# A change to a kernel

A Trainium2 kernel in raw Bass. Each change is traced through the code before it is run; then its result is given, and at the end why.

## The inputs

From the reference program:

~~~python
kernel_name = 'mk_cond_resid_d2_seqx_r2_80887e'
_drawn_inputs = setup_inputs
def setup_inputs(seed: int=0):
    np.random.seed(seed)
    _w = jnp.asarray
    def _rec_inputs():
        import jax
        import jax.numpy as jnp
        _rk = jax.random.key(seed)
        x = 0.5 + 0.2887 * jax.random.normal(jax.random.fold_in(_rk, 1), (2, 2048, 512), jnp.float32)
        _lenS = 2048 - jax.random.randint(jax.random.fold_in(_rk, 7), (2,), 0, max(1, 2048 // 4) + 1, jnp.int32)
        _lenS2 = 2048 - jax.random.randint(jax.random.fold_in(_rk, 8), (2,), 0, max(1, 2048 // 4) + 1, jnp.int32)
        condB_zX = jax.random.uniform(jax.random.fold_in(_rk, 11), (2,), jnp.float32, 0.0, 0.983423)
        condB_zY = jax.random.uniform(jax.random.fold_in(_rk, 12), (2,), jnp.float32, 0.0, 0.979075)
        condB_zR = jax.random.uniform(jax.random.fold_in(_rk, 13), (2,), jnp.float32, 0.0, 0.9968)
        itok_B_0_2 = jax.random.randint(jax.random.fold_in(_rk, 14), (2,), 0, 3, jnp.int32)
        return (x, condB_zX, condB_zY, condB_zR, itok_B_0_2)
    x, condB_zX, condB_zY, condB_zR, itok_B_0_2 = _rec_inputs()
    def _L0_cond_setup():
        import jax, jax.numpy as jnp
        import numpy as np
        key = jax.random.key(seed)
        k1, k2, k3, k4 = jax.random.split(key, 4)
        B, H, W = (64, 512, 512)
        return {'y': jax.random.uniform(k1, (B, H, W), dtype=jnp.float32), 'zX': jax.random.uniform(k2, (B, 1), dtype=jnp.float32), 'zY': jax.random.uniform(k3, (B, 1), dtype=jnp.float32), 'zR': jax.random.uniform(k4, (B, 1), dtype=jnp.float32), 'dx': 1, 'dy': 1}
    _L0_cond_all = _L0_cond_setup()
    _L0_cond_in = {k: v for k, v in _L0_cond_all.items() if k in ()}
    del _L0_cond_all
    def _L1_cond_setup():
        import jax, jax.numpy as jnp
        import numpy as np
        NEG_INF = -1e+30
        key = jax.random.key(seed)
        k1, k2, k3, k4, k5 = jax.random.split(key, 5)
        B, S, D, A = (16, 512, 512, 128)
        hidden = jax.random.normal(k1, (B, S, D), dtype=jnp.float32)
        W1 = jax.random.normal(k2, (D, A), dtype=jnp.float32) / np.sqrt(D)
        b1 = jax.random.normal(k3, (A,), dtype=jnp.float32) * 0.01
        v = jax.random.normal(k4, (A,), dtype=jnp.float32) / np.sqrt(A)
        prompt_type_ids = jax.random.randint(k5, (B,), 0, 3, dtype=jnp.int32)
        return {'hidden': hidden, 'W1': W1, 'b1': b1, 'v': v, 'prompt_type_ids': prompt_type_ids}
    _L1_cond_all = _L1_cond_setup()
    _L1_cond_in = {k: v for k, v in _L1_cond_all.items() if k in ('W1', 'b1', 'v')}
    del _L1_cond_all
    return {'x': x, 'condB_zX': condB_zX, 'condB_zY': condB_zY, 'condB_zR': condB_zR, 'itok_B_0_2': itok_B_0_2, 'L1_cond_W1': _L1_cond_in['W1'], 'L1_cond_b1': _L1_cond_in['b1'], 'L1_cond_v': _L1_cond_in['v']}
def setup_inputs(seed=0):
    import zlib
    import numpy as np
    out = dict(_drawn_inputs(seed))
    spreads = {}
    factors = {}
    for name, (base, spread) in spreads.items():
        noise = np.random.default_rng([zlib.crc32(name.encode()), seed]).standard_normal(out[name].shape)
        drawn = base * np.exp(spread * noise) if base else spread * noise
        out[name] = jnp.asarray(drawn.astype(out[name].dtype))
    for name, factor in factors.items():
        out[name] = (out[name] * factor).astype(out[name].dtype)
    return out
~~~

## The kernel

This version passes the check below. Parts that the changes do not touch are left out, as marked.

~~~python
from contextlib import ExitStack
import concourse.bass as bass
from concourse import mybir
NB = 2
S = 2048
D = 512
A = 128
P = 128
DC = D // P
R = P - 2
KG = 8
GB = 4
FULL = 2 * KG
REST = S - FULL * R
HALF = P // 2
PAIRS = NB * KG + 1
LAST = NB * FULL
TILES = LAST + 1
BIG = 1.0e30
V_MAX = 20.0
CLAMP = 80.0
XS = 4
OS = 6
ORDER = (0, 2, 1, 3)
ASIDE = (3, 5, 6, 7, 9, 10, 11, 13, 14, 15)
def build(nc, x, zX, zY, zR, itok, W1, b1, v, out):
    f32, i32 = mybir.dt.float32, mybir.dt.int32
    ALU, ACT = mybir.AluOpType, mybir.ActivationFunctionType
    ctx = ExitStack()
    with ctx:
        def sb(name, shape, dt=f32):
            return ctx.enter_context(nc.sbuf_tensor(name, shape, dt))
        def pb(name, shape):
            return ctx.enter_context(nc.psum_tensor(name, shape, f32))
        def sem(name):
            return ctx.enter_context(nc.semaphore(name))
        X1 = sb("X1", [P, TILES, D])
        xin = sb("xin", [P, XS, 2, D])
        XT = sb("XT", [P, S])[:, :]
        lr = sb("lr", [P, 3, 2, D])
        sq = sb("sq", [P, 3, 2, D])
        x1T = sb("x1T", [P, 2, DC, GB * P])
        outs = sb("outs", [P, OS, D])
# ... lines 44 to 47 left out
        ident = sb("ident", [P, P])
        offd = sb("offd", [P, P])
        tri = sb("tri", [P, 3, P])
        maskT = sb("maskT", [P, 2, P])
        triC = sb("triC", [P, 2, P])
        onesC = sb("onesC", [P, 3, P])
        scl = sb("scl", [P, 2])
        bia = sb("bia", [P, 2])
        W1s = sb("W1s", [P, DC, A])
        vb = sb("vb", [A, 2])
        zrow = sb("zrow", [1, 3, NB])
        vabs = sb("vabs", [A, 1])
        z = sb("z", [P, 3, 3])
        cdia = sb("cdia", [P, 3])
        nzR = sb("nzR", [P, 3])
# ... lines 63 to 88 left out
        near = ab[:, 0:2, :].rearrange("p s (q h d) -> p s q h d", q=2, h=2)
# ... lines 90 to 93 left out
        xps = pb("xps", [P, 2, D])
        tps = pb("tps", [P, 2, D])
        U = pb("U", [P, 2, D])
        hps = pb("hps", [P, D])
        sps = pb("sps", [P, D])
        LC, LN = 64, 128
        unit = hTz[0:1, :]
        rows = M4[0:1, 1, 0:2, :]
        zall, col, total, tall = sps[:, 256:262], U[:, 1, 0:2], sps[:, 264:265], sps[:, 265:267]
        s_x = [[sem(f"s_x_slot{k}_{h}") for h in range(2)] for k in range(XS)]
        s_small = sem("s_small")
        s_ti = sem("s_ti")
        s_w = sem("s_w")
        s_rows = sem("s_rows")
        s_zall = sem("s_zall")
        s_col = sem("s_col")
        s_vb = sem("s_vb")
        s_tf = sem("s_tf")
        s_tok = sem("s_tok")
        s_set = sem("s_set")
        s_z = sem("s_z")
        s_one = sem("s_one")
        s_con = sem("s_con")
        s_pat = sem("s_pat")
        s_msk = sem("s_msk")
        s_pool = sem("s_pool")
        s_tri = sem("s_tri")
        s_vabs = sem("s_vabs")
        s_v1 = sem("s_v1")
        s_bia = sem("s_bia")
        s_fast = sem("s_fast")
        s_sq = sem("s_sq")
        s_lr = sem("s_lr")
        s_A = sem("s_A")
        s_near = [sem(f"s_near_slot{k}") for k in range(2)]
        s_u = sem("s_u")
        s_ux = sem("s_ux")
        s_ud = sem("s_ud")
        s_sqd = sem("s_sqd")
        s_vert = sem("s_vert")
        s_ev = sem("s_ev")
        s_T = sem("s_T")
        s_xT = sem("s_xT")
        s_h = sem("s_h")
        s_hT = sem("s_hT")
        s_hz = sem("s_hz")
# ... lines 140 to 151 left out
        s_o = sem("s_o")
        s_store = [sem(f"s_store{k}") for k in range(OS)]
# ... lines 154 to 160 left out
        def tiles_of(p):
            return (2 * p,) if p == PAIRS - 1 else (2 * p, 2 * p + 1)
        def kind(p):
            return 2 if p == PAIRS - 1 else p % 2
        def group(k):
            return tuple(range(GB * k, GB * k + GB))
        def in_order(j):
            return LAST if j == LAST else GB * (j // GB) + ORDER[j % GB]
        def place(i):
            k, b = divmod(i, GB)
            return b // 2, R * (2 * k + b % 2)
        def bank(j):
            if j < LAST - 2:
                return U[:, j % 2, :]
            return tps[:, 0, :] if j == LAST else xps[:, j % 2, :]
        def carried(j):
            i = in_order(j)
            n, r = place(i)
            if r == R * (FULL - 1):
                return HALF * n, LAST
            return 0, i + 1 if i % 2 == 0 else i + GB - 1
        def aside(p):
            return sum(q <= p for q in ASIDE)
        def inside(p):
            return p + 1 - aside(p)
        def home(p):
            return U if p in (1, 3) else xps
        def gone(p):
            return {1: 0, 2: 1, 3: 2, 4: 3}.get(p, p)
        def loads_of(p, h):
            if p == PAIRS - 1:
                return 4 if h == 0 else 0
            return 3 if p < NB and h == 0 else 1
        def loaded(p, h):
            return 16 * sum(loads_of(q, h) for q in range(p % XS, p + 1, XS))
        def near_loaded(p):
            return 16 * sum(5 if q < NB else 4 for q in ASIDE if q <= p and (aside(q) - aside(p)) % 2 == 0)
        def stored(q):
            return 16 * (len(range(q, TILES, OS)) + (1 if LAST % OS == q else 0))
        @block.sync
        def _(sp):
            def load(p):
                to = xin[:, p % XS, :, :]
                if p >= XS:
                    q = p - XS
                    sp.wait_ge(s_lr, q + 1)
                    if q in ASIDE:
                        sp.wait_ge(s_ux, aside(q))
                    else:
                        sp.wait_ge(s_sq, inside(q))
                        sp.wait_ge(s_A, inside(q))
                if p == PAIRS - 1:
                    for n in range(NB):
                        at = HALF * n
                        sp.dma_start(to[at:at + REST + 1, 0, :], x[n, S - REST - 1:S, :]).then_inc(s_x[p % XS][0], 16)
                        sp.dma_start(to[at + REST + 1:at + REST + 2, 0, :], x[n, S - 2:S - 1, :]).then_inc(s_x[p % XS][0], 16)
                    return
                for h, i in enumerate(tiles_of(p)):
                    n, r = place(i)
                    if r == 0:
                        sp.dma_start(to[2:P, h, :], x[n, 1:P - 1, :]).then_inc(s_x[p % XS][h], 16)
                        sp.dma_start(to[0:1, h, :], x[n, 1:2, :]).then_inc(s_x[p % XS][h], 16)
                        sp.dma_start(to[1:2, h, :], x[n, 0:1, :]).then_inc(s_x[p % XS][h], 16)
                    else:
                        sp.dma_start(to[:, h, :], x[n, r - 1:r - 1 + P, :]).then_inc(s_x[p % XS][h], 16)
                if p in ASIDE:
                    m = aside(p)
                    if m > 2:
                        sp.wait_ge(s_ud, m - 2)
                    for h, i in enumerate(tiles_of(p)):
                        n, r = place(i)
                        for q in range(2):
                            at = r - 2 + 2 * q
                            sp.dma_start(near[:, m % 2, q, h, :], x[n, at:at + P, :]).then_inc(s_near[m % 2], 16)
            def store(j):
                i = in_order(j)
                src = outs[:, j % OS, :]
                sp.wait_ge(s_o, j + 1)
                if i == LAST:
                    for n in range(NB):
                        at = HALF * n + 1
                        sp.dma_start(out[n, S - REST:S, :], src[at:at + REST, :]).then_inc(s_store[j % OS], 16)
                else:
                    n, r = place(i)
                    sp.dma_start(out[n, r:r + R, :], src[1:R + 1, :]).then_inc(s_store[j % OS], 16)
            load(0)
            load(1)
            load(2)
            sp.dma_start(W1s[:, :, :], W1.rearrange("(p c) a -> p c a", c=DC)).then_inc(s_w, 16)
            for p in range(3, 2 * XS - 1):
                load(p)
            for k in range(KG):
                j = GB * (k - 1)
                for h in range(2):
                    if 2 * k + 2 * XS - 1 + h < PAIRS:
                        load(2 * k + 2 * XS - 1 + h)
                    if k >= 1:
                        store(j + 2 * h)
                        store(j + 2 * h + 1)
            for j in range(GB * (KG - 1), LAST):
                store(j)
            store(LAST)
            for q in range(OS):
                sp.wait_ge(s_store[q], stored(q))
        def x_there(eng, p, h):
            eng.wait_ge(s_x[p % XS][h], loaded(p, h))
        @block.scalar
        def _(act):
            for q, zz in enumerate((zX, zY, zR)):
                act.dma_start(zrow[:, q, :], zz.rearrange("(o n) -> o n", o=1)).then_inc(s_small, 16)
            act.dma_start(rows[:, 0, :], v.rearrange("(o a) -> o a", o=1)).then_inc(s_rows, 16)
            act.dma_start(rows[:, 1, :], b1.rearrange("(o a) -> o a", o=1)).then_inc(s_rows, 16)
            act.dma_start(ti[:, :], itok.rearrange("(o n) -> o n", o=1)).then_inc(s_ti, 16)
            act.wait_ge(s_one, 1)
            nc.scalar.activation(spare[:, :], one[:, :], ACT.Exp)
            def squared(p):
                w = len(tiles_of(p))
                for h in range(w):
                    x_there(act, p, h)
                if p >= 3:
                    act.wait_ge(s_ev, p - 2)
                nc.scalar.activation(sq[:, p % 3, 0:w, :], xin[:, p % XS, 0:w, :], ACT.Square).then_inc(s_sq, 1)
            def factor_of_x(p):
                n = kind(p)
                for h in range(2):
                    x_there(act, p, h)
                act.wait_ge(s_ev, gone(p))
                act.wait_ge(s_tri, 2)
                nc.scalar.activation(home(p)[:, :, :], xin[:, p % XS, :, :], ACT.Identity,
                                     bias=cdia[:, n:n + 1], scale=nzR[:, n:n + 1]).then_inc(s_u, 1)
            def keep_x1T(i):
                k = i // GB
                b = i - GB * k
                act.wait_ge(s_T, i + 1)
                if k >= 2:
                    act.wait_ge(s_h, k)
                nc.scalar.activation(x1T[:, k % 2, :, b * P:(b + 1) * P],
                                     tps[:, i % 2, :].rearrange("p (c t) -> p c t", c=DC), ACT.Copy).then_inc(s_xT, 1)
            def tanh(k):
                act.wait_ge(s_h, k + 2)
                if k >= 1:
                    act.wait_ge(s_s, k)
                if k == 0:
                    act.wait_ge(s_vb, 1)
                nc.scalar.activation(hT[:, :], hps[:, :], ACT.Tanh, bias=vb[:, 1:2]).then_inc(s_hT, 1)
            def tanh_last():
                act.wait_ge(s_hz, 1)
                nc.scalar.activation(hTz[:, :], xps[:, 0, 0:P], ACT.Tanh, bias=vb[:, 1:2]).then_inc(s_hzT, 1)
            def exp(k):
                i = GB * k
                act.wait_ge(s_s, k + 1)
                if k == 0:
                    act.wait_ge(s_bia, 2)
                nc.scalar.activation(e[:, i:i + GB], sps[:, i:i + GB], ACT.Exp,
                                     bias=bia[:, 0:1], scale=scl[:, 0:1]).then_inc(s_e, 1)
            def exp_last():
                act.wait_ge(s_s, KG)
                nc.scalar.activation(e[:, LAST:TILES], sps[:, LAST:TILES], ACT.Exp,
                                     bias=bia[:, 1:2], scale=scl[:, 1:2]).then_inc(s_e, 1)
            def weights(k):
                act.wait_ge(s_e, k + 1)
                if k >= 2:
                    act.wait_ge(s_U, GB * (k - 1))
                if k == 0:
                    act.wait_ge(s_msk, 2)
                for m in range(GB):
                    i = in_order(GB * k + m)
                    nc.scalar.activation(M4[:, k % 2, i - GB * k, :], maskT[:, 0, :], ACT.Copy, scale=e[:, i:i + 1]).then_inc(s_M, 1)
            def weights_last():
                act.wait_ge(s_e, KG + 1)
                nc.scalar.activation(Mz[:, :], maskT[:, 1, :], ACT.Copy, scale=e[:, LAST:TILES]).then_inc(s_M, 1)
            def carry(j):
                at, to = carried(j)
                act.wait_ge(s_U, j + 1)
                act.wait_ge(s_T, to + 1)
                nc.scalar.activation(X1[at:at + 1, to, :], bank(j)[0:1, :], ACT.Copy).then_inc(s_cz, 1)
            def columns():
                act.wait_ge(s_col, 1)
                nc.scalar.activation(vb[:, :], col, ACT.Copy).then_inc(s_vb, 1)
                nc.scalar.activation(vabs[:, :], col[:, 0:1], ACT.Abs).then_inc(s_vabs, 1)
                act.wait_ge(s_ti, 16)
                nc.scalar.activation(tfrow[:, :], ti[:, :], ACT.Copy).then_inc(s_tf, 1)
            columns()
            squared(0)
            squared(1)
            squared(2)
            for i in (0, 1):
                keep_x1T(i)
            factor_of_x(3)
            for i in (2, 3):
                keep_x1T(i)
            squared(4)
            for k in range(KG):
# ... lines 354 to 381 left out
                    carry(j + 2)
                    carry(j + 3)
                weights(k)
            weights_last()
            for j in range(GB * (KG - 1), LAST):
                carry(j)
            act.wait_ge(s_fast, 1)
            short = act.value_load(fasti[0:1, 0:1])
            with act.If(short == 0):
                for n in range(NB):
                    act.wait_ge(s_arg[n], 1)
                    nc.scalar.activation(ab[:, :, :], ab[:, :, :], ACT.Exp).then_inc(s_exp[n], 1)
                    for q, w in enumerate((w0, w1, w2)):
                        act.wait_ge(s_arg[n], 2)
                        nc.scalar.activation(w, w, ACT.Exp).then_inc(s_exp[n], 1)
                    for q in range(OS):
                        act.wait_ge(s_store[q], stored(q))
                    for c in range(DC):
                        act.wait_ge(s_nat[n], c + 1)
# ... lines 401 to 404 left out
                        at = HALF * n + 1
                        act.dma_start(out[n, S - REST:S, cols], natm[at:at + REST, :]).then_inc(s_gst[n], 16)
                    act.wait_ge(s_gst[n], 48 * DC)
            with act.Else():
                act.nop()
        @block.gpsimd
        def _(pool):
            seq = [0]
            def link(ins):
                seq[0] += 1
                ins.then_inc(s_pool, 1)
                pool.wait_ge(s_pool, seq[0])
            def left_right(p):
                w = len(tiles_of(p))
                src, to = xin[:, p % XS, 0:w, :], lr[:, p % 3, 0:w, :]
                for h in range(w):
                    x_there(pool, p, h)
                if p >= 3:
                    pool.wait_ge(s_ev, p - 2)
                pool.tensor_tensor(to[:, :, 0:D:D - 1], src[:, :, 1:D - 1:D - 3], src[:, :, 1:D - 1:D - 3], ALU.add)
                pool.tensor_tensor(to[:, :, 1:D - 1], src[:, :, 0:D - 2], src[:, :, 2:D], ALU.add).then_inc(s_lr, 1)
            def above_below(p):
                m = aside(p)
                pool.wait_ge(s_near[m % 2], near_loaded(p))
                pool.wait_ge(s_ev, p - 2)
                pool.tensor_tensor(sq[:, p % 3, :, :], near[:, m % 2, 0, :, :], near[:, m % 2, 1, :, :], ALU.add).then_inc(s_ud, 1)
            def local(p):
                left_right(p)
                if p in ASIDE:
                    above_below(p)
            pool.memset(one[:, :], 1.0).then_inc(s_one, 1)
            pool.memset(unit, 1.0).then_inc(s_one, 1)
            link(pool.memset(scl[:, 0:1], 1.0))
            link(pool.affine_select(out=scl[:, 0:1], in_=scl[:, 0:1], compare_op=ALU.is_ge, fill=0.0, base=R,
# ... lines 439 to 447 left out
            for side in (1, -1):
                link(pool.affine_select(out=offd[:, :], in_=offd[:, :], compare_op=ALU.not_equal, fill=1.0, base=side,
                                        pattern=[[-1, P]], channel_multiplier=1))
            pool.nop().then_inc(s_con, 1)
            pool.wait_ge(s_set, 3)
            for q in range(2):
# ... lines 454 to 460 left out
            link(pool.memset(maskT[0:1, 0, 0:1], 1.0))
            pool.nop().then_inc(s_msk, 1)
            def sums(k):
                for h in range(2):
                    pool.wait_ge(s_e, k + 1)
                    pool.wait_ge(s_cs, 2 * k + h + 1)
                    q = 2 * k + h
                    pool.tensor_tensor(cs[:, :, q + 1], cs[:, :, q], e[:, GB * k + h:GB * k + h + 3:2], ALU.add).then_inc(s_cs, 1)
            for p in range(5):
                local(p)
            for k in range(KG):
                if 2 * k + 5 < PAIRS:
                    local(2 * k + 5)
                sums(k)
                if 2 * k + 6 < PAIRS:
                    local(2 * k + 6)
        @block.vector
        def _(dve):
            vec = nc.vector
            def chain(s):
                seq = [0]
                def link(ins):
                    seq[0] += 1
                    ins.then_inc(s, 1)
                    dve.wait_ge(s, seq[0])
                return link
            link = chain(s_dve)
            glink = [chain(s) for s in s_dg]
            def settings():
                vec.memset(ident[:, :], 0.0).then_inc(s_set, 1)
                vec.memset(offd[:, :], 0.0).then_inc(s_set, 1)
                vec.memset(maskT[:, :, :], 1.0).then_inc(s_set, 1)
                link(vec.memset(scl[:, 1:2], 0.0))
                for n in range(NB):
                    link(vec.memset(scl[HALF * n:HALF * n + REST, 1:2], 1.0))
                    link(vec.memset(scl[HALF * n:HALF * n + 1, 1:2], 0.0))
                    link(vec.memset(scl[HALF * n + REST:HALF * n + REST + 1, 1:2], 1.0))
                link(vec.memset(onesC[:, :, :], 0.0))
                vec.memset(cs[:, :, 0:1], 0.0).then_inc(s_cs, 1)
                dve.wait_ge(s_pat, 1)
                for q, (a, b) in enumerate(((1, P), (1, HALF), (HALF + 1, P))):
                    link(vec.tensor_copy(onesC[:, q, a:b], scl[:, 0:1].to_broadcast([P, b - a])))
                link(vec.tensor_copy(cnt[:, :], cnti[:, :]))
                link(vec.tensor_copy(cnt[HALF:P, FULL:FULL + 1], cnt[HALF:P, FULL + 1:FULL + 2]))
                vec.memset(cnt[0:1, :], 1.0).then_inc(s_msk, 1)
            def constants():
                dve.wait_ge(s_zall, 1)
                each = zall.rearrange("p (q n) -> p q n", n=NB)
                for n in range(NB):
                    half = slice(HALF * n, HALF * (n + 1))
                    link(vec.tensor_copy(z[half, :, 2:3], each[half, :, n:n + 1]))
                link(vec.tensor_copy(z[:, :, 0:2], each))
                vec.tensor_scalar(nzR[:, :], z[:, 2, :], -1.0, None, ALU.mult).then_inc(s_z, 1)
                link(vec.tensor_tensor(cdia[:, :], z[:, 0, :], z[:, 1, :], ALU.add))
                link(vec.scalar_tensor_tensor(out=cdia[:, :], in0=cdia[:, :], scalar=-2.0, in1=z[:, 2, :], op0=ALU.mult, op1=ALU.add))
                link(vec.tensor_scalar(cdia[:, :], cdia[:, :], 1.0, None, ALU.add))
                dve.wait_ge(s_con, 1)
            def tridiagonal(n):
                by = U[:, 0, n * P:(n + 1) * P]
                link(vec.tensor_scalar(by, ident[:, :], cdia[:, n:n + 1], None, ALU.mult))
                vec.scalar_tensor_tensor(out=tri[:, n, :], in0=offd[:, :], scalar=z[:, 1, n:n + 1], in1=by,
                                         op0=ALU.mult, op1=ALU.add).then_inc(s_tri, 1)
            def evict(p):
                w, n, to = len(tiles_of(p)), kind(p), home(p)[:, 0:len(tiles_of(p)), :]
                if p in ASIDE:
                    m = aside(p)
                    dve.wait_ge(s_u, m)
                    vec.tensor_tensor(to, to, xin[:, p % XS, :, :], ALU.mult).then_inc(s_ux, 1)
                    dve.wait_ge(s_ux, m)
                    dve.wait_ge(s_ud, m)
                    vec.scalar_tensor_tensor(out=to, in0=sq[:, p % 3, :, :], scalar=z[:, 1, n:n + 1], in1=to,
                                             op0=ALU.mult, op1=ALU.add).then_inc(s_vert, 1)
                    dve.wait_ge(s_vert, m)
                else:
                    m = inside(p)
                    dve.wait_ge(s_A, m)
                    dve.wait_ge(s_sq, m)
                    vec.scalar_tensor_tensor(out=to, in0=sq[:, p % 3, 0:w, :], scalar=nzR[:, n:n + 1], in1=to,
                                             op0=ALU.mult, op1=ALU.add).then_inc(s_sqd, 1)
                    dve.wait_ge(s_sqd, m)
                dve.wait_ge(s_lr, p + 1)
                vec.scalar_tensor_tensor(out=X1[:, 2 * p:2 * p + w, :], in0=lr[:, p % 3, 0:w, :], scalar=z[:, 0, n:n + 1], in1=to,
                                         op0=ALU.mult, op1=ALU.add).then_inc(s_ev, 1)
            def biases():
                dve.wait_ge(s_v1, 1)
                for q in range(2):
                    vec.tensor_scalar(bia[:, q:q + 1], total, scl[:, q:q + 1], -1.0, ALU.mult, ALU.mult).then_inc(s_bia, 1)
            def decision():
                vec.tensor_copy(tf[:, :], tall).then_inc(s_tok, 1)
                link(vec.tensor_scalar(f[:, 0:1], tall[:, 0:1], 0.0, None, ALU.is_equal))
                link(vec.tensor_scalar(f[:, 1:2], tall[:, 1:2], 0.0, f[:, 0:1], ALU.is_equal, ALU.mult))
                vec.tensor_scalar(fasti[:, :], total, V_MAX, f[:, 1:2], ALU.is_le, ALU.mult).then_inc(s_fast, 1)
            def types():
                dve.wait_ge(s_tok, 1)
# ... lines 555 to 565 left out
            def first_carries():
                for n in range(NB):
                    i = 2 * n
                    dve.wait_ge(s_T, i + 1)
                    vec.memset(X1[0:1, i, :], 0.0).then_inc(s_c, 1)
            def factors(k):
                i = GB * k
                dve.wait_ge(s_L, k + 1)
                if k == KG - 1:
                    dve.wait_ge(s_Lz, 1)
                count = cnt[:, 2 * k:2 * k + 2].rearrange("p (o h) -> p o h", o=1).to_broadcast([P, NB, 2])
                vec.tensor_tensor(sps[:, LN + i:LN + i + GB].rearrange("p (n h) -> p n h", n=NB),
                                  sps[:, LC + i:LC + i + GB].rearrange("p (n h) -> p n h", n=NB), count, ALU.mult).then_inc(s_lc, 1)
                dve.wait_ge(s_lc, k + 1)
                vec.reciprocal(fac[:, i:i + GB], sps[:, LN + i:LN + i + GB]).then_inc(s_f, 1)
            def factors_last():
                dve.wait_ge(s_Lz, 1)
                vec.tensor_tensor(sps[:, LN + LAST:LN + TILES], sps[:, LC + LAST:LC + TILES], cnt[:, FULL:FULL + 1], ALU.mult).then_inc(s_lc, 1)
                dve.wait_ge(s_lc, KG + 1)
                vec.reciprocal(fac[:, LAST:TILES], sps[:, LN + LAST:LN + TILES]).then_inc(s_f, 1)
            def output(j):
                i = in_order(j)
                dve.wait_ge(s_U, j + 1)
                dve.wait_ge(s_f, j // GB + 1)
                if j >= OS:
                    dve.wait_ge(s_store[j % OS], 16 * (j // OS))
                if j < LAST:
                    dve.wait_ge(s_cz, j + 1)
                vec.scalar_tensor_tensor(out=outs[:, j % OS, :], in0=bank(j), scalar=fac[:, i:i + 1], in1=X1[:, i, :],
                                         op0=ALU.mult, op1=ALU.add).then_inc(s_o, 1)
            def middle(j):
                output(j)
                output(j + 1)
            def ending():
                middle(GB * (KG - 2))
                middle(GB * (KG - 2) + 2)
                factors(KG - 1)
                factors_last()
                for j in range(GB * (KG - 1), TILES):
                    output(j)
            settings()
            constants()
            tridiagonal(0)
            tridiagonal(1)
            biases()
            decision()
            for p in range(4):
                evict(p)
            for k in range(KG - 1):
                j = GB * (k - 1)
                if k >= 1:
                    middle(j)
                evict(2 * k + 4)
# ... lines 619 to 626 left out
            def general(n):
                lk = glink[n]
                a_f, b_f, a_b, b_b = (ab[:, q, :] for q in range(4))
                def turned(to, full, rest):
                    for h in range(2):
                        lk(vec.transpose(tb[:, :, :], full(h)))
# ... lines 633 to 646 left out
                def score_columns(h):
                    lk(vec.tensor_copy(wide, col[:, :, 2 * n + h:2 * n + h + 1].to_broadcast([P, KG, P])))
                    return wide
# ... lines 650 to 690 left out
                for c in range(DC):
# ... lines 692 to 717 left out
                        for b in range(2):
                            at = HALF * n + 32 * b
                            lk(vec.tensor_copy(natm[at:at + 32, 32 * q:32 * q + 32], tbm[32 * q:32 * q + 32, 32 * b:32 * b + 32]))
                    half = slice(HALF * n, HALF * (n + 1))
                    lk(vec.tensor_tensor(natm[half, :], natm[half, :], X1[half, LAST, cols], ALU.add))
                    vec.nop().then_inc(s_nat[n], 1)
            dve.wait_ge(s_fast, 1)
            short = dve.value_load(fasti[0:1, 0:1])
            with dve.If(short == 0):
                ending()
                types()
                for n in range(NB):
                    general(n)
            with dve.Else():
                ending()
        @block.tensor
        def _(pe):
            mm = nc.tensor.matmul
            def stencil(p):
                n = kind(p)
                pe.wait_ge(s_tri, 1 if p == 0 else max(n + 1, 2))
                if gone(p) >= 1:
                    pe.wait_ge(s_ev, gone(p))
                for h, i in enumerate(tiles_of(p)):
                    x_there(pe, p, h)
                    last = mm(home(p)[:, h, :], tri[:, n, :], xin[:, p % XS, h, :], start=True, stop=True)
                last.then_inc(s_A, 1)
            def turn(i):
                pe.wait_ge(s_ev, i // 2 + 1)
                if i >= 2:
                    pe.wait_ge(s_xT, i - 1)
                for c in range(DC):
                    last = nc.tensor.transpose(tps[:, i % 2, c * P:(c + 1) * P], X1[:, i, c:D:DC], ident[:, :])
                last.then_inc(s_T, 1)
            def w1_product(k, part=slice(0, GB * P)):
                pe.wait_ge(s_xT, GB * k + part.stop // P)
                if k >= 1:
                    pe.wait_ge(s_hT, k)
                else:
                    pe.wait_ge(s_w, 16)
                for c in range(DC):
                    last = mm(hps[:, part], W1s[:, c, :], x1T[:, k % 2, c, part], start=(c == 0), stop=(c == DC - 1))
                last.then_inc(s_h, 1)
            def w1_last():
                pe.wait_ge(s_xT, TILES)
                pe.wait_ge(s_ev, PAIRS)
                for c in range(DC):
                    last = mm(xps[:, 0, 0:P], W1s[:, c, :], x1T[:, KG % 2, c, 0:P], start=(c == 0), stop=(c == DC - 1))
                last.then_inc(s_hz, 1)
            def scores(k):
                pe.wait_ge(s_hT, k + 1)
                if k >= 1:
                    pe.wait_ge(s_f, k)
                else:
                    pe.wait_ge(s_fast, 1)
                for b, i in enumerate(group(k)):
                    last = mm(sps[:, i:i + 1], hT[:, b * P:(b + 1) * P], vb[:, 0:1], start=True, stop=True)
                if k == KG - 1:
                    pe.wait_ge(s_hzT, 1)
                    last = mm(sps[:, LAST:TILES], hTz[:, :], vb[:, 0:1], start=True, stop=True)
                last.then_inc(s_s, 1)
            def lengths(k):
                i = GB * k
                to = sps[:, LC + i:LC + i + GB]
                pe.wait_ge(s_e, KG + 1 if k == KG - 1 else k + 1)
                pe.wait_ge(s_msk, 2)
                pe.wait_ge(s_cs, 2 * k + 2)
                mm(to, triC[:, 0, :], e[:, i:i + GB], start=True, stop=False)
                mm(to, onesC[:, 0, :], cs[:, :, 2 * k:2 * k + 2], start=False, stop=True).then_inc(s_L, 1)
            def lengths_last():
                to = sps[:, LC + LAST:LC + TILES]
                pe.wait_ge(s_cs, 2 * KG + 1)
                mm(to, triC[:, 1, :], e[:, LAST:TILES], start=True, stop=False)
                mm(to, onesC[:, 1, :], cs[:, 0, FULL:FULL + 1], start=False, stop=False)
                mm(to, onesC[:, 2, :], cs[:, 1, FULL:FULL + 1], start=False, stop=True).then_inc(s_Lz, 1)
            def pooled(j):
                i, k = in_order(j), j // GB
                pe.wait_ge(s_M, j + 1)
                if j == 0:
                    pe.wait_ge(s_tri, 3)
                if j == LAST:
                    pe.wait_ge(s_cz, LAST)
                elif j >= 2:
                    pe.wait_ge(s_cz, j - 1)
                else:
                    pe.wait_ge(s_c, j + 1)
                if 2 <= j < LAST - 2:
                    pe.wait_ge(s_o, j - 1)
                weights = Mz[:, :] if j == LAST else M4[:, k % 2, i - GB * k, :]
                mm(bank(j), weights, X1[:, i, :], start=True, stop=True).then_inc(s_U, 1)
            def warm(*widths):
                for w in widths:
                    mm(hps[:, 0:w], one[:, 0:1].to_broadcast([P, P]), one[:, 0:1].to_broadcast([P, w]), start=True, stop=True)
            pe.wait_ge(s_one, 2)
            warm(448, 448)
            pe.wait_ge(s_small, 48)
            mm(zall, unit, zrow[:, :, :], start=True, stop=True).then_inc(s_zall, 1)
            pe.wait_ge(s_rows, 32)
            mm(col[:, 0:1], rows[:, 0, :], one[0:1, 0:1], start=True, stop=True)
            mm(col[:, 1:2], rows[:, 1, :], one[0:1, 0:1], start=True, stop=True).then_inc(s_col, 1)
            warm(192)
            pe.wait_ge(s_z, 1)
            pe.wait_ge(s_vabs, 1)
            pe.wait_ge(s_tf, 1)
            mm(total, one[:, 0:1].to_broadcast([A, P]), vabs[:, :], start=True, stop=True)
            mm(tall, unit, tfrow[:, :], start=True, stop=True).then_inc(s_v1, 1)
            stencil(0)
            stencil(1)
            warm(256)
            for i in (0, 1):
                turn(i)
            stencil(2)
            for i in (2, 3):
                turn(i)
            w1_product(0, slice(0, 2 * P))
            w1_product(0, slice(2 * P, GB * P))
            for k in range(KG):
# ... lines 835 to 850 left out
                if k + 1 < KG:
                    for i in group(k + 1)[2:4]:
                        turn(i)
                if k >= 1:
                    pooled(j + 2)
                    pooled(j + 3)
                lengths(k)
            lengths_last()
            for j in range(GB * (KG - 1), TILES):
                pooled(j)
_INS = ["x", "condB_zX", "condB_zY", "condB_zR", "itok_B_0_2", "L1_cond_W1", "L1_cond_b1", "L1_cond_v"]
def kernel(**inputs):
    import numpy as np
    import concourse.bacc as bacc
    from concourse.bass_utils import run_bass_kernel_spmd
    nc = bacc.Bacc("TRN2", target_bir_lowering=False, num_devices=1)
    arrays, args = {}, []
    for name in _INS:
        a = np.ascontiguousarray(inputs[name])
        arrays[f"in_{name}"] = a
        args.append(nc.dram_tensor(f"in_{name}", a.shape, mybir.dt.from_np(a.dtype), kind="ExternalInput").ap())
    out = nc.dram_tensor("out", (NB, S, D), mybir.dt.float32, kind="ExternalOutput").ap()
    build(nc, *args, out)
    r = run_bass_kernel_spmd(nc, [arrays], core_ids=[0])
    return r.results[0]["out"]
~~~

## The check

Each version is built for the chip and then run in the instruction-level simulator with its race detector on. The run must end, and the outputs must be finite and agree with the reference within bounds. A version can fail by a data race, a semaphore race, a deadlock, NaN or inf, wrong values, a read of memory that it has not written, or a refusal by the build. The simulator fills memory that was never written with NaN and refuses most reads of bytes that still belong to an earlier tile.

## Change 1, to the kernel above

~~~diff
--- before.py
+++ after.py
@@ -52,6 +52,7 @@
         triC = sb("triC", [P, 2, P])
         onesC = sb("onesC", [P, 3, P])
         scl = sb("scl", [P, 2])
+        nscl = sb("nscl", [P, 2])
         bia = sb("bia", [P, 2])
         W1s = sb("W1s", [P, DC, A])
         vb = sb("vb", [A, 2])
@@ -99,7 +100,8 @@
         LC, LN = 64, 128
         unit = hTz[0:1, :]
         rows = M4[0:1, 1, 0:2, :]
-        zall, col, total, tall = sps[:, 256:262], U[:, 1, 0:2], sps[:, 264:265], sps[:, 265:267]
+        zall, zhalf, col = sps[:, 256:262], U[:, 1, 0:6], tps[:, 0, 0:2]
+        total, tall = sps[:, 264:265], sps[:, 265:267]
         s_x = [[sem(f"s_x_slot{k}_{h}") for h in range(2)] for k in range(XS)]
         s_small = sem("s_small")
         s_ti = sem("s_ti")
@@ -112,9 +114,13 @@
         s_tok = sem("s_tok")
         s_set = sem("s_set")
         s_z = sem("s_z")
+        s_zh = sem("s_zh")
+        s_zlast = sem("s_zlast")
         s_one = sem("s_one")
         s_con = sem("s_con")
         s_pat = sem("s_pat")
+        s_scl = sem("s_scl")
+        s_nscl = sem("s_nscl")
         s_msk = sem("s_msk")
         s_pool = sem("s_pool")
         s_tri = sem("s_tri")
@@ -130,6 +136,11 @@
         s_ux = sem("s_ux")
         s_ud = sem("s_ud")
         s_sqd = sem("s_sqd")
+        s_A0 = sem("s_A0")
+        s_sq0 = sem("s_sq0")
+        s_lr0 = sem("s_lr0")
+        s_sqd0 = sem("s_sqd0")
+        s_ev0 = sem("s_ev0")
         s_vert = sem("s_vert")
         s_ev = sem("s_ev")
         s_T = sem("s_T")
@@ -219,41 +230,49 @@
                     n, r = place(i)
                     if r == 0:
                         sp.dma_start(to[2:P, h, :], x[n, 1:P - 1, :]).then_inc(s_x[p % XS][h], 16)
+                    else:
+                        sp.dma_start(to[:, h, :], x[n, r - 1:r - 1 + P, :]).then_inc(s_x[p % XS][h], 16)
+                for h, i in enumerate(tiles_of(p)):
+                    n, r = place(i)
+                    if r == 0:
                         sp.dma_start(to[0:1, h, :], x[n, 1:2, :]).then_inc(s_x[p % XS][h], 16)
                         sp.dma_start(to[1:2, h, :], x[n, 0:1, :]).then_inc(s_x[p % XS][h], 16)
-                    else:
-                        sp.dma_start(to[:, h, :], x[n, r - 1:r - 1 + P, :]).then_inc(s_x[p % XS][h], 16)
-                if p in ASIDE:
-                    m = aside(p)
-                    if m > 2:
-                        sp.wait_ge(s_ud, m - 2)
-                    for h, i in enumerate(tiles_of(p)):
-                        n, r = place(i)
-                        for q in range(2):
-                            at = r - 2 + 2 * q
-                            sp.dma_start(near[:, m % 2, q, h, :], x[n, at:at + P, :]).then_inc(s_near[m % 2], 16)
+            def load_near(p):
+                m = aside(p)
+                if m > 2:
+                    sp.wait_ge(s_ud, m - 2)
+                for h, i in enumerate(tiles_of(p)):
+                    n, r = place(i)
+                    for q in range(2):
+                        at = r - 2 + 2 * q
+                        sp.dma_start(near[:, m % 2, q, h, :], x[n, at:at + P, :]).then_inc(s_near[m % 2], 16)
             def store(j):
                 i = in_order(j)
                 src = outs[:, j % OS, :]
                 sp.wait_ge(s_o, j + 1)
                 if i == LAST:
-                    for n in range(NB):
-                        at = HALF * n + 1
-                        sp.dma_start(out[n, S - REST:S, :], src[at:at + REST, :]).then_inc(s_store[j % OS], 16)
+                    sp.dma_start(out[0, S - REST:S, :], src[1:REST + 1, :]).then_inc(s_store[j % OS], 16)
                 else:
                     n, r = place(i)
                     sp.dma_start(out[n, r:r + R, :], src[1:R + 1, :]).then_inc(s_store[j % OS], 16)
             load(0)
             load(1)
             load(2)
-            sp.dma_start(W1s[:, :, :], W1.rearrange("(p c) a -> p c a", c=DC)).then_inc(s_w, 16)
-            for p in range(3, 2 * XS - 1):
+            load(3)
+            sp.dma_start(W1s[:, :, :], W1.rearrange("(c p) a -> p c a", p=P)).then_inc(s_w, 16)
+            load_near(3)
+            for p in range(4, 2 * XS - 1):
                 load(p)
+                if p in ASIDE:
+                    load_near(p)
             for k in range(KG):
                 j = GB * (k - 1)
                 for h in range(2):
-                    if 2 * k + 2 * XS - 1 + h < PAIRS:
-                        load(2 * k + 2 * XS - 1 + h)
+                    p = 2 * k + 2 * XS - 1 + h
+                    if p < PAIRS:
+                        load(p)
+                    if p in ASIDE:
+                        load_near(p)
                     if k >= 1:
                         store(j + 2 * h)
                         store(j + 2 * h + 1)
@@ -273,6 +292,11 @@
             act.dma_start(ti[:, :], itok.rearrange("(o n) -> o n", o=1)).then_inc(s_ti, 16)
             act.wait_ge(s_one, 1)
             nc.scalar.activation(spare[:, :], one[:, :], ACT.Exp)
+            def squared_first():
+                x_there(act, 0, 0)
+                nc.scalar.activation(sq[:, 0, 0, :], xin[:, 0, 0, :], ACT.Square).then_inc(s_sq0, 1)
+                x_there(act, 0, 1)
+                nc.scalar.activation(sq[:, 0, 1, :], xin[:, 0, 1, :], ACT.Square).then_inc(s_sq, 1)
             def squared(p):
                 w = len(tiles_of(p))
                 for h in range(w):
@@ -340,10 +364,25 @@
                 nc.scalar.activation(vabs[:, :], col[:, 0:1], ACT.Abs).then_inc(s_vabs, 1)
                 act.wait_ge(s_ti, 16)
                 nc.scalar.activation(tfrow[:, :], ti[:, :], ACT.Copy).then_inc(s_tf, 1)
+            def halves():
+                act.wait_ge(s_zh, 1)
+                each = zhalf.rearrange("p (q n) -> p q n", n=NB)
+                for n in range(NB):
+                    half = slice(HALF * n, HALF * (n + 1))
+                    nc.scalar.activation(z[half, :, 2:3], each[half, :, n:n + 1], ACT.Copy).then_inc(s_zlast, 1)
+            def biases():
+                act.wait_ge(s_v1, 1)
+                act.wait_ge(s_nscl, 1)
+                for q in range(2):
+                    nc.scalar.activation(bia[:, q:q + 1], total, ACT.Copy, scale=nscl[:, q:q + 1]).then_inc(s_bia, 1)
+            halves()
             columns()
-            squared(0)
+            act.wait_ge(s_scl, 1)
+            nc.scalar.activation(nscl[:, :], scl[:, :], ACT.Copy, scale=-1.0).then_inc(s_nscl, 1)
+            squared_first()
             squared(1)
             squared(2)
+            biases()
             for i in (0, 1):
                 keep_x1T(i)
             factor_of_x(3)
@@ -385,6 +424,8 @@
             weights_last()
             for j in range(GB * (KG - 1), LAST):
                 carry(j)
+            act.wait_ge(s_o, TILES)
+            act.dma_start(out[1, S - REST:S, :], outs[HALF + 1:HALF + REST + 1, LAST % OS, :]).then_inc(s_store[LAST % OS], 16)
             act.wait_ge(s_fast, 1)
             short = act.value_load(fasti[0:1, 0:1])
             with act.If(short == 0):
@@ -414,6 +455,12 @@
                 seq[0] += 1
                 ins.then_inc(s_pool, 1)
                 pool.wait_ge(s_pool, seq[0])
+            def left_right_first():
+                src, to = xin[:, 0, :, :], lr[:, 0, :, :]
+                for h, s_done in enumerate((s_lr0, s_lr)):
+                    x_there(pool, 0, h)
+                    pool.tensor_tensor(to[:, h, 0:D:D - 1], src[:, h, 1:D - 1:D - 3], src[:, h, 1:D - 1:D - 3], ALU.add)
+                    pool.tensor_tensor(to[:, h, 1:D - 1], src[:, h, 0:D - 2], src[:, h, 2:D], ALU.add).then_inc(s_done, 1)
             def left_right(p):
                 w = len(tiles_of(p))
                 src, to = xin[:, p % XS, 0:w, :], lr[:, p % 3, 0:w, :]
@@ -466,7 +513,8 @@
                     pool.wait_ge(s_cs, 2 * k + h + 1)
                     q = 2 * k + h
                     pool.tensor_tensor(cs[:, :, q + 1], cs[:, :, q], e[:, GB * k + h:GB * k + h + 3:2], ALU.add).then_inc(s_cs, 1)
-            for p in range(5):
+            left_right_first()
+            for p in range(1, 5):
                 local(p)
             for k in range(KG):
                 if 2 * k + 5 < PAIRS:
@@ -498,6 +546,7 @@
                 link(vec.memset(onesC[:, :, :], 0.0))
                 vec.memset(cs[:, :, 0:1], 0.0).then_inc(s_cs, 1)
                 dve.wait_ge(s_pat, 1)
+                vec.nop().then_inc(s_scl, 1)
                 for q, (a, b) in enumerate(((1, P), (1, HALF), (HALF + 1, P))):
                     link(vec.tensor_copy(onesC[:, q, a:b], scl[:, 0:1].to_broadcast([P, b - a])))
                 link(vec.tensor_copy(cnt[:, :], cnti[:, :]))
@@ -505,12 +554,9 @@
                 vec.memset(cnt[0:1, :], 1.0).then_inc(s_msk, 1)
             def constants():
                 dve.wait_ge(s_zall, 1)
-                each = zall.rearrange("p (q n) -> p q n", n=NB)
-                for n in range(NB):
-                    half = slice(HALF * n, HALF * (n + 1))
-                    link(vec.tensor_copy(z[half, :, 2:3], each[half, :, n:n + 1]))
-                link(vec.tensor_copy(z[:, :, 0:2], each))
-                vec.tensor_scalar(nzR[:, :], z[:, 2, :], -1.0, None, ALU.mult).then_inc(s_z, 1)
+                vec.tensor_copy(z[:, :, 0:2], zall.rearrange("p (q n) -> p q n", n=NB)).then_inc(s_z, 1)
+                dve.wait_ge(s_z, 1)
+                dve.wait_ge(s_zlast, 2)
                 link(vec.tensor_tensor(cdia[:, :], z[:, 0, :], z[:, 1, :], ALU.add))
                 link(vec.scalar_tensor_tensor(out=cdia[:, :], in0=cdia[:, :], scalar=-2.0, in1=z[:, 2, :], op0=ALU.mult, op1=ALU.add))
                 link(vec.tensor_scalar(cdia[:, :], cdia[:, :], 1.0, None, ALU.add))
@@ -520,6 +566,16 @@
                 link(vec.tensor_scalar(by, ident[:, :], cdia[:, n:n + 1], None, ALU.mult))
                 vec.scalar_tensor_tensor(out=tri[:, n, :], in0=offd[:, :], scalar=z[:, 1, n:n + 1], in1=by,
                                          op0=ALU.mult, op1=ALU.add).then_inc(s_tri, 1)
+            def evict_first():
+                for h in range(2):
+                    dve.wait_ge(s_A if h else s_A0, 1)
+                    dve.wait_ge(s_sq if h else s_sq0, 1)
+                    vec.scalar_tensor_tensor(out=xps[:, h, :], in0=sq[:, 0, h, :], scalar=nzR[:, 0:1], in1=xps[:, h, :],
+                                             op0=ALU.mult, op1=ALU.add).then_inc(s_sqd if h else s_sqd0, 1)
+                    dve.wait_ge(s_sqd if h else s_sqd0, 1)
+                    dve.wait_ge(s_lr if h else s_lr0, 1)
+                    vec.scalar_tensor_tensor(out=X1[:, h, :], in0=lr[:, 0, h, :], scalar=z[:, 0, 0:1], in1=xps[:, h, :],
+                                             op0=ALU.mult, op1=ALU.add).then_inc(s_ev if h else s_ev0, 1)
             def evict(p):
                 w, n, to = len(tiles_of(p)), kind(p), home(p)[:, 0:len(tiles_of(p)), :]
                 if p in ASIDE:
@@ -541,11 +597,8 @@
                 dve.wait_ge(s_lr, p + 1)
                 vec.scalar_tensor_tensor(out=X1[:, 2 * p:2 * p + w, :], in0=lr[:, p % 3, 0:w, :], scalar=z[:, 0, n:n + 1], in1=to,
                                          op0=ALU.mult, op1=ALU.add).then_inc(s_ev, 1)
-            def biases():
+            def decision():
                 dve.wait_ge(s_v1, 1)
-                for q in range(2):
-                    vec.tensor_scalar(bia[:, q:q + 1], total, scl[:, q:q + 1], -1.0, ALU.mult, ALU.mult).then_inc(s_bia, 1)
-            def decision():
                 vec.tensor_copy(tf[:, :], tall).then_inc(s_tok, 1)
                 link(vec.tensor_scalar(f[:, 0:1], tall[:, 0:1], 0.0, None, ALU.is_equal))
                 link(vec.tensor_scalar(f[:, 1:2], tall[:, 1:2], 0.0, f[:, 0:1], ALU.is_equal, ALU.mult))
@@ -606,10 +659,10 @@
             settings()
             constants()
             tridiagonal(0)
+            link(vec.tensor_scalar(nzR[:, :], z[:, 2, :], -1.0, None, ALU.mult))
             tridiagonal(1)
-            biases()
-            decision()
-            for p in range(4):
+            evict_first()
+            for p in range(1, 4):
                 evict(p)
             for k in range(KG - 1):
                 j = GB * (k - 1)
@@ -721,6 +774,7 @@
                     half = slice(HALF * n, HALF * (n + 1))
                     lk(vec.tensor_tensor(natm[half, :], natm[half, :], X1[half, LAST, cols], ALU.add))
                     vec.nop().then_inc(s_nat[n], 1)
+            decision()
             dve.wait_ge(s_fast, 1)
             short = dve.value_load(fasti[0:1, 0:1])
             with dve.If(short == 0):
@@ -733,9 +787,14 @@
         @block.tensor
         def _(pe):
             mm = nc.tensor.matmul
+            def stencil_first():
+                pe.wait_ge(s_tri, 1)
+                for h, s_done in enumerate((s_A0, s_A)):
+                    x_there(pe, 0, h)
+                    mm(xps[:, h, :], tri[:, 0, :], xin[:, 0, h, :], start=True, stop=True).then_inc(s_done, 1)
             def stencil(p):
                 n = kind(p)
-                pe.wait_ge(s_tri, 1 if p == 0 else max(n + 1, 2))
+                pe.wait_ge(s_tri, max(n + 1, 2))
                 if gone(p) >= 1:
                     pe.wait_ge(s_ev, gone(p))
                 for h, i in enumerate(tiles_of(p)):
@@ -743,11 +802,14 @@
                     last = mm(home(p)[:, h, :], tri[:, n, :], xin[:, p % XS, h, :], start=True, stop=True)
                 last.then_inc(s_A, 1)
             def turn(i):
-                pe.wait_ge(s_ev, i // 2 + 1)
+                if i == 0:
+                    pe.wait_ge(s_ev0, 1)
+                else:
+                    pe.wait_ge(s_ev, i // 2 + 1)
                 if i >= 2:
                     pe.wait_ge(s_xT, i - 1)
                 for c in range(DC):
-                    last = nc.tensor.transpose(tps[:, i % 2, c * P:(c + 1) * P], X1[:, i, c:D:DC], ident[:, :])
+                    last = nc.tensor.transpose(tps[:, i % 2, c * P:(c + 1) * P], X1[:, i, c * P:(c + 1) * P], ident[:, :])
                 last.then_inc(s_T, 1)
             def w1_product(k, part=slice(0, GB * P)):
                 pe.wait_ge(s_xT, GB * k + part.stop // P)
@@ -769,6 +831,8 @@
                 if k >= 1:
                     pe.wait_ge(s_f, k)
                 else:
+                    pe.wait_ge(s_bia, 2)
+                if k == KG - 1:
                     pe.wait_ge(s_fast, 1)
                 for b, i in enumerate(group(k)):
                     last = mm(sps[:, i:i + 1], hT[:, b * P:(b + 1) * P], vb[:, 0:1], start=True, stop=True)
@@ -809,21 +873,21 @@
                 for w in widths:
                     mm(hps[:, 0:w], one[:, 0:1].to_broadcast([P, P]), one[:, 0:1].to_broadcast([P, w]), start=True, stop=True)
             pe.wait_ge(s_one, 2)
-            warm(448, 448)
+            warm(448, 320)
             pe.wait_ge(s_small, 48)
             mm(zall, unit, zrow[:, :, :], start=True, stop=True).then_inc(s_zall, 1)
+            mm(zhalf, unit, zrow[:, :, :], start=True, stop=True).then_inc(s_zh, 1)
             pe.wait_ge(s_rows, 32)
             mm(col[:, 0:1], rows[:, 0, :], one[0:1, 0:1], start=True, stop=True)
             mm(col[:, 1:2], rows[:, 1, :], one[0:1, 0:1], start=True, stop=True).then_inc(s_col, 1)
             warm(192)
+            stencil_first()
             pe.wait_ge(s_z, 1)
             pe.wait_ge(s_vabs, 1)
             pe.wait_ge(s_tf, 1)
             mm(total, one[:, 0:1].to_broadcast([A, P]), vabs[:, :], start=True, stop=True)
             mm(tall, unit, tfrow[:, :], start=True, stop=True).then_inc(s_v1, 1)
-            stencil(0)
             stencil(1)
-            warm(256)
             for i in (0, 1):
                 turn(i)
             stencil(2)
@@ -854,9 +918,14 @@
                 if k >= 1:
                     pooled(j + 2)
                     pooled(j + 3)
-                lengths(k)
+                if k < KG - 1:
+                    lengths(k)
+            last = GB * (KG - 1)
+            pooled(last)
+            pooled(last + 1)
+            lengths(KG - 1)
             lengths_last()
-            for j in range(GB * (KG - 1), TILES):
+            for j in range(last + 2, TILES):
                 pooled(j)
 _INS = ["x", "condB_zX", "condB_zY", "condB_zR", "itok_B_0_2", "L1_cond_W1", "L1_cond_b1", "L1_cond_v"]
 def kernel(**inputs):
~~~

### Trace

1. Hunks in order.
- `nscl` [P,2] is new in SBUF. `zhalf` takes U[:,1,0:6], and `col` moves from U bank 1 to tps bank 0.
- New semaphores: s_zh, s_zlast, s_scl, s_nscl, and s_A0, s_sq0, s_lr0, s_sqd0, s_ev0.
- SP: `load` is reordered, `load_near` is split out, W1s comes after load(3) as "(c p)", and LAST's second store moves to ACT.
- ACT: `squared_first`, `halves`, `biases`, the nscl copy and the store.
- Pool: `left_right_first`.
- DVE: s_scl nop, shorter `constants`, later nzR, `evict_first`, and `decision` after the loop.
- PE: `stencil_first`, turn(0) on s_ev0, contiguous transposes, new waits in `scores`, zhalf matmul, fewer warms, and a new tail order.

2. Space and legality. nscl adds 8 bytes of data per partition, a small growth. ACT reads PSUM and writes SBUF, both allowed. `z[half, :, 2:3]` is 64x3x1, equal to `each[half, :, n:n+1]`. The Pool operands are all SBUF.

3. Loads. place(0)=(0,0), place(1)=(0,126) and place(2)=(1,0). Pair 0 still gives three DMAs on h=0 and one on h=1, so loaded(0,0)=48 and loaded(0,1)=16. Only full counts are waited for, so the order among the three does not matter. load(4) rewrites slot 0 after s_lr 1, s_sq 1 and s_A 1. Could it run while half 0 is still being read? Each of the three is raised by the h=1 instruction. MATMULs complete in program order, and the ACT queue is strict FIFO. The Pool cores each take their own partitions in order, and the completion of h=1 needs all eight. Half 0 has been read by then.

4. Near. load_near(3) has m=1 and no wait; load_near(6) has m=3 and waits s_ud 1. The counts in near_loaded are untouched, and the loop reaches p=7 to 15 once each. above_below(3) needs s_ev 1, which comes from pair 0, whose load is long issued. No cycle appears.

5. zhalf and col. PE writes zall (sps), zhalf (U bank 1), then col (tps bank 0). ACT reads zhalf during the col matmuls, in different banks. The next U bank 1 write is stencil(1), behind s_tri 2; DVE passed `dve.wait_ge(s_zlast, 2)` before either tridiagonal. The next tps bank 0 write is turn(0), and PE has earlier passed `pe.wait_ge(s_vabs, 1)`, raised by the last reader of col. DVE's `by` lies in U bank 0, and stencil(1) waits for its readers. In `score_columns`, col is indexed in three dimensions, so it appears to be a local of `general`; that line is left out.

6. z and nzR. DVE writes columns 0:2 and ACT writes column 2. cdia reads all three after `s_z` 1 and `s_zlast` 2. Does any reader take nzR under the old meaning of s_z? PE waits s_z only to reuse sps, and zall's read is covered by it. factor_of_x waits s_tri 2, raised after the linked nzR; evict_first follows on DVE behind the same link. Every printed reader is ordered.

7. scl to nscl to bia. Column 1 of scl is written by linked memsets. Column 0 is Pool's, and DVE passes s_pat before `vec.nop().then_inc(s_scl, 1)`. A nop does not signal engine completion, but the links already waited for the scl writes, so it need not. ACT writes nscl = -scl, waits s_nscl, and writes bia = total * nscl, equal to the old value. exp(0) waits s_bia 2.

8. Pair 0 halves. stencil_first needs s_tri 1, whose sources (zall, zhalf, s_con) come earlier. DVE on xps bank 0 overlaps PE on xps bank 1, which is allowed. The h=1 steps bring s_sq, s_A, s_sqd, s_lr and s_ev to 1, matching inside(0)=1, and evict(1) expects 2. turn(0) reads X1[:,0,:] after s_ev0; turn(1) waits s_ev 1. stencil(2) reuses xps after s_ev 1, once both halves are evicted. left_right(3) and sq slot reuse likewise wait for s_ev 1 or more.

9. Feature mapping. x1T[p,c,t] = X1[t,128c+p] and W1s[p,c,a] = W1[128c+p,a], so the sum over p and c is the same contraction. turn covers LAST too, if the left-out loop calls it.

10. sps with the late decision. PE writes total and tall, then s_v1. ACT reads total for bia, and scores(0) waits s_bia 2, so no PE write meets that read. Later matmuls with start=True clear bits, not data; score, length and LN columns end below 162, so 264:267 survive. The decision runs after the DVE loop over k=0..6. Its peers could be exp(6) or lengths(6), but factors(6), whose call is in the left-out lines, must lie in that loop since `ending` only calls factors(7). It waits s_L 7, which lies behind e of group 6. scores(7) waits s_f 7 and s_fast 1. So nothing printed touches sps during the decision. Does DVE need scores(7) before it? The last middle in the loop is at 20, using pooled 20 to 23, and the evicts reach pair 16. Neither uses scores(7). The exact calls of lines 619-626 and 835-850 are left out.

11. tf, f and fasti are written later than before; f is read only in `decision` itself, behind the links, and the printed readers of tf and fasti are types (s_tok) and the value_loads (s_fast).

12. PE tail. In k=7, j=24: pooled(24) to (27), then pooled(28) waits s_M 29, s_cz 27 and s_o 27. ACT does carry(26) and carry(27) before weights(7), giving s_cz 28 without s_U 29. DVE's ending does outputs 24 to 27 before factors(7), giving s_o 28. pooled(29) wants s_cz 28 and s_o 28: both arrive without lengths(7). pooled(30) wants s_o 29, whose output(28) needs factors(7); lengths(7) and lengths_last precede it. No cycle.

13. Last store. REST=32, LAST=32, slot 2. stored(2)=16*(6+1)=112: six from SP, one from ACT. output(32) waits 80, from j=2 to 26. Could ACT's increment meet that wait? ACT issues only after s_o 33, which output(32) raises. SP's final wait takes the full 112, so ACT's DMA has landed. ACT's s_o wait precedes its If, and both DVE branches run `ending`, while all carries precede it on ACT. Source rows 65:97 match the old ones.

14. Weighing. No fault follows from the printed lines. The riskiest new access is the late read of total and tall in sps; `pe.wait_ge(s_fast, 1)` at k == KG - 1, with s_f before it, closes it. The remaining doubt is in the left-out loop bodies. The forecast is that the version passes.

Verdict before the run: it passes the check (chance of passing: 87 in 100).

### Result

The version passed the check.

## Why change 1 passed

A near version failed with a data race:

~~~text
PsumBankConflict: PSUM bank conflict (core 0): PE WRITE(U) and the earlier Activation READ(U) both use PSUM bank 5, partitions 0-31, and nothing orders them: the earlier instruction is Activation instruction #8 and engine PE is only synchronized with Activation instructions through #0.
Prior Instruction I-256 : ACT Activation wait:S[s_zh]>=1 out=[dt.float32@z_set+2:[[9, 64], [3, 3]]] in=[dt.float32@U_set+520:[[1024, 64], [2, 3]], 0, 1, 0] func=ActivationFunctionType.Copy  update:S[s_zlast]++1
[cut]
~~~

From that version to this one:

~~~diff
--- before.py
+++ after.py
@@ -101,6 +101,6 @@
         unit = hTz[0:1, :]
         rows = M4[0:1, 1, 0:2, :]
-        zall, col, total, tall = sps[:, 256:262], U[:, 1, 0:2], sps[:, 264:265], sps[:, 265:267]
-        zhalf = U[:, 1, 8:14]
+        zall, zhalf, col = sps[:, 256:262], U[:, 1, 0:6], tps[:, 0, 0:2]
+        total, tall = sps[:, 264:265], sps[:, 265:267]
         s_x = [[sem(f"s_x_slot{k}_{h}") for h in range(2)] for k in range(XS)]
         s_small = sem("s_small")
~~~

The riskiest place is the new ScalarE read of `zhalf` in `halves`. PE writes `zhalf`, raises s_zh and goes on. Its next wait, `pe.wait_ge(s_rows, 32)`, counts DMAs only, so the two `col` matmuls can run while ACT still reads. In the near version `col` was `U[:, 1, 0:2]` and `zhalf` was `U[:, 1, 8:14]`: other columns, same bank. The message names PE WRITE(U) against the Activation read waiting on s_zh at `U_set+520`, in bank 5. The PE instruction is cut from it, but it is likely a `col` matmul, since stencil(1) waits for s_tri 2.

This version puts `col` in `tps[:, 0, 0:2]`. The next PE write of U bank 1, stencil(1), follows `dve.wait_ge(s_zlast, 2)` through s_tri. The next write of tps bank 0, turn(0), follows `pe.wait_ge(s_vabs, 1)`. The Trainium skill's PSUM page states the deciding rule, and the message agrees: two engines must be ordered per bank and 32-partition quadrant, disjoint columns or not. In the kernel before the change, `col` was alone in that bank then, and `zall` was in sps.

On a chip. No chip run of this version is shown, and a pass in the simulator leaves that open.

The trace in hindsight. The forecast was right. Step 5 decided it: it puts the `zhalf` read beside the `col` matmuls, "in different banks", and names the waits before both reuses. Step 12 is false: "pooled(30) wants s_o 29"; the guard `2 <= j < LAST - 2` ends at j=29, and pooled(30) takes only s_M 31 and s_cz 29. Its finding of no cycle still holds. Step 10 is also wrong that "The last middle in the loop is at 20, using pooled 20 to 23": `middle(20)` makes only outputs 20 and 21, and since `ending` starts at 24, outputs 22 and 23 must come from left-out lines of the loop. None of these needs scores(7), so its conclusion holds. Step 14 ranked the late read of total above the bank move that the near run shows as the fragile one. Step 10 rested on left-out lines for factors(6), step 12 for the early k=7 calls, and step 7 for the raise of s_pat; the pass settles these in the simulator only.

To carry over. When a change gives a second engine a PSUM operand to read, list the PE writes to that whole bank between the signal and the next wait that covers the read; disjoint columns do not separate them.
